# A change to a kernel

A Trainium2 kernel in raw Bass. Each change is traced through the code before it is run; then its result is given, and at the end why.

## The inputs

From the reference program:

~~~python
kernel_name = 'mk_decoder_postln_d1_seqx_r4_8e2ea2'
~~~

The reference program's inputs, by name, type and shape:

~~~text
x: float32 [32, 256, 256]
ctx_1024: float32 [32, 77, 256]
L0_attn_w_qkv: float32 [256, 768]
L0_attn_b_qkv: float32 [768]
L0_attn_w_proj: float32 [256, 256]
L0_attn_b_proj: float32 [256]
L0_xattn_w_q: float32 [256, 1024]
L0_xattn_w_k: float32 [256, 1024]
L0_xattn_w_v: float32 [256, 1024]
L0_xattn_w_o: float32 [1024, 256]
L0_ffn_k0: bool [512, 1024]
L0_ffn_k1: bool [1024, 1024]
L0_ffn_k2: bool [1024, 256]
L0_ffn_s0: float32 []
L0_ffn_s1: float32 []
L0_ffn_s2: float32 []
~~~

## The kernel

This version passes the check below. Parts that the changes do not touch are left out, as marked.

~~~python
from contextlib import ExitStack
import concourse.bass as bass
from concourse import mybir
F32 = mybir.dt.float32
F32R = mybir.dt.float32r
F16 = mybir.dt.float16
BF16 = mybir.dt.bfloat16
U8 = mybir.dt.uint8
ALU = mybir.AluOpType
ACT = mybir.ActivationFunctionType
AX_X = mybir.AxisListType.X
P = 128
# ... lines 13 to 15 left out
def nth(i, per, k):
    return i * per + k
def decoder_layer(nc, x, ctx, w_qkv, b_qkv, w_proj, b_proj, w_q, w_k, w_v, w_o, k0, k1, k2, s0, s1, s2, out):
    B, S, D = x.shape
    SK = ctx.shape[1]
    H = 16
    HD = D // H
    XD = w_q.shape[1] // H
    F = k1.shape[0]
    KD = D // P
    TB = S // P
    NP = H // 2
    KX = w_q.shape[1] // P
    KF = F // P
# ... lines 30 to 37 stand in the diff
    with ExitStack() as stack:
        def sb(name, shape, dt):
            return stack.enter_context(nc.sbuf_tensor(name, shape, dt))
        def sem(name):
            return stack.enter_context(nc.semaphore(name))
        wqkv_h = sb("wqkv_h", [P, KD, 3 * D], F32R)
        wqkv_l = sb("wqkv_l", [P, KD, 3 * D], F32R)
        wp_h = sb("wp_h", [P, KD, D], F32R)
        wp_l = sb("wp_l", [P, KD, D], F32R)
# ... lines 47 to 50 left out
        wo_h = sb("wo_h", [P, KX, D], F32R)
        wo_l = sb("wo_l", [P, KX, D], F32R)
        w0 = sb("w0", [P, KD, F], F16)
        w1 = sb("w1", [P, KF, F], F16)
        w2 = sb("w2", [P, KF, D], F16)
        bias_qk = sb("bias_qk", [P, 2 * KD], F32)
        bias_v = sb("bias_v", [P, TB, D], F32)
        bias_p = sb("bias_p", [P, TB, D], F32)
# ... lines 59 to 62 left out
        minus_half = sb("minus_half", [P, TB], F32)
        scal = sb("scal", [P, 3], F32)
        sgn = sb("sgn", [P, 2], F32)
        tmp2 = sb("tmp2", [P, 2], F32)
        ffn_coef = sb("ffn_coef", [P, 4], F32)
        x_in = sb("x_in", [P, TB, D], F32)
        xb = sb("xb", [P, TB, D], F32)
        xt_h = sb("xt_h", [P, KD, S], F32R)
        xt_l = sb("xt_l", [P, KD, S], F32R)
        low = sb("low", [P, KX, S], F32R)
        q2_l = low
        high = sb("high", [P, KX, S], F32R)
        q2_h = high
        q_st = sb("q_st", [P, NP, S], F32R)
        k_st = sb("k_st", [P, NP, S], F32R)
        v = sb("v", [P, TB, H, 2 * HD], F32)
        probs = sb("probs", [P, 4, 512], F32)
        probs_flat = probs[:].rearrange("p a b -> p (a b)")
        pr = probs_flat[:, 0:2 * 768].rearrange("p (n a b) -> p n a b", n=2, a=2)
        qk_h = probs_flat[:, 0:4 * S].bitcast(F32R).rearrange("p (m t) -> p m t", m=4)
        qk_l = probs_flat[:, 4 * S:8 * S].bitcast(F32R).rearrange("p (m t) -> p m t", m=4)
# ... lines 84 to 91 left out
        o2 = sb("o2", [P, KX, S], F32)
# ... lines 93 to 99 left out
        r0_h = sb("r0_h", [P, KF, S], F16)
        r0_l = sb("r0_l", [P, KF, S], F16)
        r1_h = sb("r1_h", [P, KF, S], F16)
        r1_l = sb("r1_l", [P, KF, S], F16)
        y3 = sb("y3", [P, TB, D], F32)
# ... lines 105 to 116 left out
        ps = stack.enter_context(nc.psum_tensor("ps", [P, 8, 512], F32))
        w_in = [sem(f"w_in{n}") for n in range(4)]
        wkv_in = sem("wkv_in")
        kb_in = sem("kb_in")
        small_in = sem("small_in")
# ... lines 122 to 128 left out
        const_pool = sem("const_pool")
        const_dve = sem("const_dve")
        w_high = sem("w_high")
        w_low = sem("w_low")
        w_bin = sem("w_bin")
        coef = sem("coef")
        pe_xt, pe_qk, pe_v, pe_x2t, pe_ct, pe_k2, pe_v2 = (sem("pe_" + n) for n in "xt qk v x2t ct k2 v2".split())
        pe_sq, pe_mt, pe_st, pe_pv, pe_pj, pe_x1t = (sem("pe_" + n) for n in "sq mt st pv pj x1t".split())
        pe_q2, pe_sq2, pe_mt2, pe_st2, pe_pv2, pe_iv, pe_wo = (
            sem("pe_" + n) for n in "q2 sq2 mt2 st2 pv2 iv wo".split())
        pe_z0, pe_z1, pe_z2 = (sem("pe_" + n) for n in "z0 z1 z2".split())
        a_xt, a_qk, a_x2t, a_ct, a_k2, a_v2, a_nm, a_p, a_o, a_oh, a_x1t, a_q2, a_nm2, a_p2, a_o2, a_ih, a_o2h, a_r0, a_r1, a_y3 = (
            sem("a_" + n) for n in "xt qk x2t ct k2 v2 nm p o oh x1t q2 nm2 p2 o2 ih o2h r0 r1 y3".split())
        d_xt, d_qk, d_v, d_x2t, d_k2, d_mx, d_rc, d_on, d_ol, d_y1, d_x1, d_x1t, d_q2, d_mx2, d_is, d_il = (
            sem("d_" + n) for n in "xt qk v x2t k2 mx rc on ol y1 x1 x1t q2 mx2 is il".split())
        d_o2, d_o2l, d_y2, d_x2, d_r0, d_r1, d_y3, d_out = (
            sem("d_" + n) for n in "o2 o2l y2 x2 r0 r1 y3 out".split())
# ... lines 146 to 154 left out
        def column_pieces(n, stage, dst):
            if n:
                return [(stage, dst[:])]
            pieces = [(stage[:, :, 2 * D:], dst[:, :, 2 * D:])]
            for kk in range(KD):
                for m in range(2 * KD):
                    src = stage[:, kk, (m // 2) * D:(m // 2 + 1) * D].rearrange("p (n e d) -> p e d n", e=2, d=HD)
                    pieces.append((src[:, m % 2], dst[:, kk, m * P:(m + 1) * P].rearrange("p (d n) -> p d n", n=NP)))
            return pieces
        qk_d = nc.dram_tensor("qk_scratch", [2, P, 2 * KD, S], F32, kind="Internal").ap()
        qk_saved = sem("qk_saved")
# ... lines 166 to 177 stand in the diff
            sp.dma_start(x_in[:], x[0].rearrange("(b p) d -> p b d", p=P)).then_inc(x_loaded, 16)
            sp.dma_start(c_in[:], ctx[0]).then_inc(c_loaded, 16)
            sp.dma_start(stage_qkv, w_qkv.rearrange("(k p) n -> p k n", p=P)).then_inc(w_in[0], 16)
            sp.dma_start(stage_p, w_proj.rearrange("(k p) n -> p k n", p=P)).then_inc(w_in[1], 16)
            for m in range(2 * KD):
                src = b_qkv[(m // 2) * D:(m // 2 + 1) * D].rearrange("(p e d) -> e d p", e=2, d=HD)[m % 2]
                sp.dma_start(bias_qk[:, m:m + 1], src, allow_slow_non_contiguous=True).then_inc(small_in, 16)
            for b in range(TB):
                sp.dma_start(bias_v[:, b, :], b_qkv[2 * D:3 * D].partition_broadcast(P)).then_inc(small_in, 16)
                sp.dma_start(bias_p[:, b, :], b_proj.partition_broadcast(P)).then_inc(small_in, 16)
            for n, s in enumerate((s0, s1, s2)):
# ... lines 189 to 202 stand in the diff
                sp.wait_ge(pe_ct, nth(j, 1, 0))
                sp.dma_start(x_in[:], x_rows[bass.ds(j * S, S), :].rearrange("(b p) d -> p b d", p=P))\
                  .then_inc(x_loaded, 16)
                sp.dma_start(c_in[:], ctx_rows[bass.ds(j * SK, SK), :]).then_inc(c_loaded, 16)
            def head_stacks(j):
                sp.wait_ge(a_qk, nth(j, 4, 4))
                sp.dma_start(qk_d[0], qk_h.bitcast(F32)).then_inc(qk_saved, 16)
                sp.wait_ge(d_qk, nth(j, 4, 4))
                sp.dma_start(qk_d[1], qk_l.bitcast(F32)).then_inc(qk_saved, 16)
                sp.wait_ge(qk_saved, nth(j, 32, 32))
                for dst, at, both, one, done in ((q_st, 0, HD, 0, q_stacked), (k_st, KD, 0, 2 * HD, k_stacked)):
                    for e in range(2):
                        src = qk_d[:, :, at + e, :].rearrange("a (d p) t -> (a d) p t", p=NP)
                        r = 64 * e + both
                        sp.dma_start(dst[r:r + 2 * HD, :, :].bitcast(F32), src).then_inc(done, 16)
                        r = 64 * e + one
                        sp.dma_start(dst[r:r + HD, :, :].bitcast(F32), src[0:HD]).then_inc(done, 16)
            def stack_max(j):
                sp.wait_ge(a_nm, nth(j, 1, 1))
                sp.wait_ge(q_stacked, nth(j, 64, 64))
                for e in range(2):
                    sp.dma_start(q_st[64 * e + ROW_M:64 * e + ROW_M + 1, :, :].bitcast(F32),
                                 neg_max[e::2, :].bitcast(F32)).then_inc(max_stacked, 16)
            def attention(i, g, more=True):
                if more:
                    load(i + 1)
                for m in range(KD):
                    sp.wait_ge(a_o, nth(i, 2, m + 1))
                    for part, dst in ((1, s_c), (0, o_c)):
                        for e in range(2):
                            sp.dma_start(dst[64 * e:64 * e + 64, m, :], o_raw[part::2, 2 * m + e, :])\
                              .then_inc(o_packed[m], 16)
                if g is not None:
# ... lines 236 to 238 left out
                    stack_max(i + 1)
            def store(f):
                sp.wait_ge(d_out, nth(f, 2, 2))
# ... lines 242 to 247 stand in the diff
            with sp.Fori(2, B - 1) as i:
                attention(i, i - 2)
            attention(B - 1, B - 3, more=False)
            store(B - 2)
            store(B - 1)
            sp.wait_ge(stored, 16 * B)
        @block.gpsimd
        def _(pool):
            pool.memset(ident[:], 0.0).then_inc(const_pool, 1)
            pool.memset(causal[:], 0.0).then_inc(const_pool, 1)
            pool.memset(head_row[:].bitcast(F32), 1.0).then_inc(const_pool, 1)
            pool.wait_ge(const_pool, 3)
            pool.affine_select(out=ident[:], in_=ident[:], compare_op=ALU.not_equal, fill=1.0, base=0,
                               pattern=[[-1, P]], channel_multiplier=1).then_inc(const_pool, 1)
            for c in (0, 2):
                tri = causal[:, c * P:(c + 1) * P]
                pool.affine_select(out=tri, in_=tri, compare_op=ALU.is_ge, fill=MASKED, base=0,
                                   pattern=[[-1, P]], channel_multiplier=1).then_inc(const_pool, 1)
            pool.affine_select(out=head_row[:], in_=head_row[:], compare_op=ALU.is_equal, fill=0.0, base=0,
                               pattern=[[-1, 4], [-32, 4], [0, SK + 1]], channel_multiplier=1).then_inc(const_pool, 1)
            pool.memset(minus_half[:], -0.5).then_inc(const_pool, 1)
            pool.memset(sum_col[:], 0.0).then_inc(const_pool, 1)
            pool.wait_ge(const_pool, 9)
            for g in range(4):
                pool.memset(sum_col[:, g, g:g + 1], 1.0).then_inc(const_pool, 1)
            pool.memset(sum_col[:, 0, 4:32], 1.0).then_inc(const_pool, 1)
            pool.wait_ge(const_pool, 14)
            pool.wait_ge(small_in, 16 * 11)
            def biased(j):
                pool.wait_ge(x_loaded, nth(j, 16, 16))
                pool.tensor_tensor(xb[:], x_in[:], bias_p[:], ALU.add).then_inc(g_xb, 1)
            def attention(i, f, g, more=True):
                for n in range(NP):
# ... lines 281 to 285 left out
                    if n == 0 and f is not None:
                        inverse_deviation(1, f)
                    if n == 6 and g is not None:
# ... lines 289 to 292 left out
            def inverse_deviation(n, i):
                pool.wait_ge(d_ag[n], nth(i, 2, 2))
                pool.sem_inc(passed_pool, 1)
                pool.tensor_scalar(var_eps[:, n, :], mv[:, n, :, 1], EPS, None, ALU.add).then_inc(g_ve[n], 1)
# ... lines 297 to 301 left out
            with pool.Fori(2, B - 1) as i:
                attention(i, i - 1, i - 2)
            attention(B - 1, B - 2, B - 3, more=False)
            inverse_deviation(1, B - 1)
            inverse_deviation(2, B - 2)
# ... lines 307 to 319 stand in the diff
            def transposed_x(j):
                act.wait_ge(pe_xt, nth(j, 1, 1))
                act.activation(xt_h[:], ps[:, 4, :], ACT.Copy).then_inc(a_xt, 1)
# ... lines 323 to 330 left out
            def cross_keys(j, n):
                act.wait_ge(pe_k2, nth(j, 2, n + 1))
                src = ps[:, 4 + n, :].rearrange("p (m t) -> p m t", m=4)
                for e in range(2):
                    act.activation(kbd_h[64 * e:64 * e + 64, 4 * n:4 * n + 4, e, 0:SK],
                                   src[64 * e:64 * e + 64, :, 0:SK], ACT.Copy).then_inc(a_k2, 1)
# ... lines 337 to 343 left out
            def residual(f, first_f):
# ... lines 345 to 347 left out
                act.activation(y3[:], x2[:], ACT.Copy).then_inc(a_y3, 1)
            def attention(i, first, f, first_f=False, more=True):
                for n in range(NP):
# ... lines 351 to 353 left out
                    b = 4 + 2 * (n % 2)
                    act.activation(pr[:, n % 2, :, :], ps[:, b:b + 2, P:512], ACT.Exp, scale=SELF_SCALE)\
                       .then_inc(a_p, 1)
# ... lines 357 to 363 stand in the diff
                        m = n // (NP - 1)
# ... lines 365 to 377 stand in the diff
                act.wait_ge(d_on, nth(i, 2, 2))
# ... lines 379 to 397 stand in the diff
                    if u < 4:
                        for e in range(2):
                            act.wait_ge(pe_st2, nth(i, 8, 2 * u + e + 1))
                            if u >= 2:
                                act.wait_ge(pe_pv2, nth(i, 4, u - 1))
                            act.activation(probs[0:SK, 2 * (u % 2) + e, :], ps[0:SK, 4 + 2 * (u % 2) + e, :],
# ... lines 404 to 406 left out
                    if u >= 1:
                        act.wait_ge(pe_pv2, nth(i, 4, u))
                        act.activation(o2[:, 2 * u - 2:2 * u, :], ps[:, 2, :], ACT.Copy).then_inc(a_o2, 1)
# ... lines 410 to 413 left out
                for u in range(4):
# ... lines 415 to 417 left out
                    act.activation(high[:, 2 * u:2 * u + 2, :], o2[:, 2 * u:2 * u + 2, :], ACT.Copy)\
                       .then_inc(a_o2h, 1)
                if more:
                    cross_values(i + 1)
# ... lines 422 to 432 stand in the diff
            attention(1, False, 0, first_f=True)
            with act.Fori(2, B - 1) as i:
                attention(i, False, i - 1)
# ... lines 436 to 485 stand in the diff
                    dve.wait_ge(d_bn[n], nth(i, 2, b + 1))
                    dve.sem_inc(passed_dve, 1)
                    dve.bn_aggr(mv[:, n, b, :], stats[:, n, b, :]).then_inc(d_ag[n], 1)
            def layer_norm_apply(n, dst, y, done, i):
                dve.wait_ge(g_rs[n], nth(i, 1, 1))
                for b in range(TB):
                    dve.tensor_scalar(dst[:, b, :], y[:, b, :], mv[:, n, b, 0:1], rstd[:, n, b:b + 1],
                                      ALU.subtract, ALU.mult).then_inc(done, 1)
            def relu_low(bank, r_h, r_l, high_done, done, f, u):
                dve.wait_ge(high_done, nth(f, 4, u + 1))
                dve.scalar_tensor_tensor(r_l[:, 2 * u:2 * u + 2, :], ps[:, bank, :].rearrange("p (a t) -> p a t", a=2),
# ... lines 497 to 503 stand in the diff
                    if not (isinstance(i, int) and i == 0 and k < 4):
                        dve.wait_ge(d_mx, nth(i, 2 * H, k - 3))
                    dve.sem_inc(passed_dve, 1)
                    dve.tensor_tensor_reduce(out=junk[:, h % 2, b * P:b * P + width], in0=ps[:, bank, keys],
                                             in1=causal[:, b * P:b * P + width], scale=1.0, scalar=LOWEST,
                                             op0=ALU.add, op1=ALU.max, accum_out=row_max[:, b, h:h + 1])\
                       .then_inc(d_mx, 1)
            def transposed_x(j):
                dve.wait_ge(a_xt, nth(j, 1, 1))
                dve.tensor_tensor(xt_l[:].rearrange("p a b -> p (a b)"), ps[:, 4, :],
                                  xt_h[:].rearrange("p a b -> p (a b)").bitcast(F32), ALU.subtract).then_inc(d_xt, 1)
            def queries_keys(j, m):
                dve.wait_ge(a_qk, nth(j, 4, 2 * (m // 2) + 2))
                dve.scalar_tensor_tensor(qk_l[:, m, :], ps[:, 6 + m // 2, (m % 2) * S:(m % 2 + 1) * S],
                                         bias_qk[:, m:m + 1], qk_h[:, m, :].bitcast(F32),
                                         ALU.add, ALU.subtract).then_inc(d_qk, 1)
            def self_values(j):
                dve.wait_ge(pe_v, nth(j, 1, 1))
                dve.tensor_tensor(v[:, :, :, 0::2].rearrange("p b h d -> p (b h) d"),
                                  ps[:, 5, :].rearrange("p (m d) -> p m d", d=HD),
                                  bias_v[:].rearrange("p b (h d) -> p (b h) d", d=HD), ALU.add).then_inc(d_v, 1)
            def self_output(i, m):
# ... lines 526 to 528 left out
                dve.tensor_tensor(o_c[:, m, :], o_c[:, m, :], s_c[:, m, :], ALU.mult).then_inc(d_on, 1)
            def self_output_low(i, m):
                dve.wait_ge(a_oh, nth(i, 2, m + 1))
                dve.tensor_tensor(o_l[:, m, :], o_c[:, m, :], o_h[:, m, :].bitcast(F32), ALU.subtract).then_inc(d_ol, 1)
            def cross_keys(j, n):
                for e in range(2):
                    dve.wait_ge(a_k2, nth(j, 4, 2 * n + e + 1))
                    rows = slice(64 * e, 64 * e + 64)
                    dve.tensor_tensor(k2_l[rows, 4 * n:4 * n + 4, 0:SK],
                                      ps[:, 4 + n, :].rearrange("p (m t) -> p m t", m=4)[rows, :, 0:SK],
                                      kbd_h[rows, 4 * n:4 * n + 4, e, 0:SK].bitcast(F32), ALU.subtract)\
                       .then_inc(d_k2, 1)
            def attention(i, first, f, g, more=True):
# ... lines 542 to 564 stand in the diff
                    for m in range(4):
                        queries_keys(i + 1, m)
                    self_values(i + 1)
                dve.wait_ge(pe_pj, nth(i, 1, 1))
                dve.tensor_tensor(x1[:].rearrange("p a b -> p (a b)"), ps[:, 4, :],
                                  xb[:].rearrange("p a b -> p (a b)"), ALU.add).then_inc(d_y1, 1)
# ... lines 571 to 580 stand in the diff
                for u in range(5):
                    if u < 4:
                        dve.wait_ge(a_q2, nth(i, 4, u + 1))
                        dve.tensor_tensor(q2_l[:, 2 * u:2 * u + 2, :].rearrange("p a b -> p (a b)"), ps[:, 6 + u % 2, :],
                                          q2_h[:, 2 * u:2 * u + 2, :].rearrange("p a b -> p (a b)").bitcast(F32),
                                          ALU.subtract).then_inc(d_q2, 1)
                    if u >= 1:
                        for t in (2 * u - 2, 2 * u - 1):
                            dve.wait_ge(pe_sq2, nth(i, KX, t + 1))
                            at = 64 * (t % 2) + t // 2
                            dve.tensor_reduce(row_max2[:, :, at:at + 33:32],
# ... lines 592 to 598 stand in the diff
                    cross_keys(i + 1, 0)
                dve.wait_ge(pe_pv2, nth(i, 4, 4))
                dve.reciprocal(inv_s, ps[:, 3, 0:S]).then_inc(d_is, 1)
                dve.wait_ge(a_ih, nth(i, 1, 1))
                dve.tensor_tensor(inv_l[:], inv_s, inv_h[:].bitcast(F32), ALU.subtract).then_inc(d_il, 1)
                for u in range(5):
                    if u < 4:
                        dve.wait_ge(pe_iv, nth(i, 4, u + 1))
                        dve.wait_ge(a_o2, nth(i, 4, u + 1))
                        o2u = o2[:, 2 * u:2 * u + 2, :].rearrange("p a b -> p (a b)")
                        dve.tensor_tensor(o2u, o2u, ps[:, 2 + u % 2, :], ALU.mult).then_inc(d_o2, 1)
                    if u == 1 and more:
                        cross_keys(i + 1, 1)
                    if u >= 1:
                        dve.wait_ge(a_o2h, nth(i, 4, u))
                        dve.tensor_tensor(low[:, 2 * u - 2:2 * u, :], o2[:, 2 * u - 2:2 * u, :],
                                          high[:, 2 * u - 2:2 * u, :].bitcast(F32), ALU.subtract).then_inc(d_o2l, 1)
                dve.wait_ge(pe_wo, nth(i, 1, 1))
                dve.tensor_tensor(x2[:], ps[:, 6:8, 0:D], x1[:], ALU.add).then_inc(d_y2, 1)
                dve.wait_ge(d_y2, nth(i, 1, 1))
                layer_norm_stats(1, x2, i)
            def transposed_x2(f):
# ... lines 621 to 642 stand in the diff
            attention(1, False, 0, None)
            with dve.Fori(2, B - 1) as i:
# ... lines 645 to 666 stand in the diff
                        last = pe.transpose(ps[:, bank, kk * S + b * P:kk * S + (b + 1) * P],
                                            src[:, b, kk * P:(kk + 1) * P], ident[:])
                last.then_inc(done, 1)
            def weights_by_tokens(dst, w_h, w_l, cols, a_h, a_l, low_ready=None):
                for n, (w, a) in enumerate(((w_h, a_h), (w_l, a_h), (w_h, a_l))):
                    if n == 2 and low_ready:
                        pe.wait_ge(*low_ready)
                    for kk in range(KD):
                        last = pe.matmul(dst, w[:, kk, cols], a[:, kk, :], start=kk == 0 and n == 0,
                                         stop=kk == KD - 1 and n == 2)
                return last
            def tokens_by_weights(dst, a_h, a_l, b, w_h, w_l, cols):
                rows = slice(b * P, (b + 1) * P)
                for n, (a, w) in enumerate(((a_h, w_h), (a_h, w_l), (a_l, w_h))):
                    for kk in range(KD):
                        last = pe.matmul(dst, a[:, kk, rows], w[:, kk, cols], start=kk == 0 and n == 0,
                                         stop=kk == KD - 1 and n == 2)
                return last
            def layer0(f, m):
                u = m // 2
                if m == 0:
                    pe.wait_ge(a_x2t, nth(f, 1, 1))
                if m >= 4 and m % 2 == 0:
                    pe.wait_ge(d_r0, nth(f, 4, u - 1))
                for half, x2t in enumerate((x2t_h, x2t_l)):
# ... lines 692 to 698 stand in the diff
            def layer1(f, q):
                m, part = q // 4, q % 4
                u = m // 2
                if q < 4:
                    pe.wait_ge(d_r0, nth(f, 4, max(q + 1, 3)))
                if q == 8:
                    pe.wait_ge(d_r0, nth(f, 4, 4))
# ... lines 706 to 712 stand in the diff
                    last.then_inc(pe_z1, 1)
            def layer2(f, b, blocks=range(KF)):
                if b == 0 and blocks[0] == 0:
                    pe.wait_ge(d_r1, nth(f, 4, 4))
                rows = slice(b * P, (b + 1) * P)
                for kk in blocks:
                    pe.matmul(ps[:, b, 0:D], r1_h[:, kk, rows], w2[:, kk, :], start=kk == 0, stop=False)
                    last = pe.matmul(ps[:, b, 0:D], r1_l[:, kk, rows], w2[:, kk, :], start=False, stop=kk == KF - 1)
                if kk == KF - 1:
                    last.then_inc(pe_z2, 1)
            def transposed_x2(f):
                pe.wait_ge(d_x2, nth(f, 2, 2))
                transposes(x2, 0, f, pe_x2t)
            def scores_by_query(i, h):
                if h >= 2:
# ... lines 728 to 734 stand in the diff
                if n >= 2:
                    pe.wait_ge(a_p, nth(i, NP, n - 1))
                for e in range(2):
                    rows = slice(64 * e, 64 * e + KST)
                    for kb in (1, 0):
                        last = pe.matmul(ps[:, 4 + 2 * (n % 2) + e, (1 - kb) * S:(2 - kb) * S],
                                         k_st[rows, n, kb * P:(kb + 1) * P], q_st[rows, n, :], start=True, stop=True)
                last.then_inc(pe_st, 1)
            def values(i, n):
                pe.wait_ge(g_p, nth(i, NP, n + 1))
                for e in range(2):
# ... lines 746 to 748 left out
                    rows = slice(32 * j, 32 * j + 32)
                    pe.matmul(ps[rows, 2 + g // 2, c:c + S], v[:, 0, h, :], pr[:, n % 2, e, P:3 * P],
                              start=True, stop=False)
                    last = pe.matmul(ps[rows, 2 + g // 2, c + P:c + S], v[:, 1, h, :], pr[:, n % 2, e, 0:P],
                                     start=False, stop=True)
                last.then_inc(pe_pv, 1)
            def cross_scores_by_query(i, t):
                if t >= 2:
                    pe.wait_ge(d_mx2, nth(i, KX, t - 1))
                for b in range(TB):
# ... lines 759 to 761 left out
            def cross_scores_by_key(i, u, between):
                if u >= 2:
                    pe.wait_ge(a_p2, nth(i, 8, 2 * u - 2))
                for e in range(2):
                    rows = slice(64 * e, 64 * e + 64)
                    for t in (2 * u, 2 * u + 1):
                        dst = ps[0:SK, 4 + 2 * (u % 2) + e, (t % 2) * S:(t % 2 + 1) * S]
                        pe.matmul(dst, kbd_h[:, t, e, 0:SK], q2_h[:, t, :], start=True, stop=False)
                        pe.matmul(dst, kbd_h[:, t, e, 0:SK], q2_l[:, t, :], start=False, stop=False)
                        pe.matmul(dst, k2_l[rows, t, 0:SK], q2_h[rows, t, :], start=False, stop=False)
                        last = pe.matmul(dst, head_row[:, t // 2, 2 * (t % 2) + e, 0:SK], neg_max2[:],
# ... lines 773 to 815 left out
            def spread_inverse(i, u):
                if u >= 2:
                    pe.wait_ge(d_o2, nth(i, 4, u - 1))
                for t in (2 * u, 2 * u + 1):
                    dst = ps[:, 2 + u % 2, (t % 2) * S:(t % 2 + 1) * S]
                    seam = (2 * t + 1) * (SK + 1)
                    pair = head_row[:].rearrange("p u j k -> p (u j k)")[:, seam - XD:seam + XD]
                    pe.matmul(dst, pair, inv_h[:], start=True, stop=False)
                    last = pe.matmul(dst, pair, inv_l[:], start=False, stop=True)
                last.then_inc(pe_iv, 1)
            def cross_keys(j, n, step):
                if n == 0 and step == 0:
                    pe.wait_ge(a_ct, nth(j, 1, 1))
                m, kk = 4 * n + step // 2, step % 2
                last = pe.matmul(ps[:, 4 + n, (m % 4) * P:(m % 4) * P + SK], wk[:, kk, m * P:(m + 1) * P],
                                 ct[:, kk, 0:SK], start=kk == 0, stop=kk == KD - 1)
                if step == 7:
                    last.then_inc(pe_k2, 1)
            def cross_values_of(j, n, kk):
                last = pe.matmul(ps[0:SK, n, :], ct[:, kk, 0:SK], wv[:, kk, n * 512:(n + 1) * 512],
                                 start=kk == 0, stop=kk == KD - 1)
                if kk == KD - 1:
                    last.then_inc(pe_v2, 1)
            def transposed_max(j):
                pe.wait_ge(d_k2, nth(j, 4, 2))
                for b in range(TB):
                    last = pe.transpose(ps[0:H, 4, b * P:(b + 1) * P], row_max[:, b, :], ident[:])
                last.then_inc(pe_mt, 1)
            def layer1_until(f, q0, q1):
                if f is not None:
# ... lines 846 to 850 left out
            def attention(i, f, g, more=True):
# ... lines 852 to 855 left out
                for n in range(NP + 1):
                    if n == 1 and f is not None:
# ... lines 858 to 860 left out
                    if n == 3 and f is not None:
                        if g is not None:
                            pe.wait_ge(d_y3, nth(g, 2, 1))
# ... lines 864 to 870 stand in the diff
                        transposed_inputs(i + 1)
                    if n >= 5 and f is not None:
                        layer0(f, n - 5)
                    if n >= 1:
                        values(i, n - 1)
                if f is not None:
# ... lines 877 to 882 left out
                if f is not None:
# ... lines 884 to 892 left out
                for b in range(TB):
                    last = tokens_by_weights(ps[:, 4, b * D:(b + 1) * D], o_h, o_l, b, wp_h, wp_l, slice(0, D))
# ... lines 895 to 918 left out
                pe.wait_ge(d_mx2, nth(i, KX, KX))
# ... lines 920 to 929 left out
                def between():
                    h = next(heads)
                    if h < 2 and f is not None:
                        pe.wait_ge(d_r1, nth(f, 4, 3 + h))
# ... lines 934 to 960 left out
                for t in range(KX):
                    if t % 2 == 0:
                        pe.wait_ge(a_o2h, nth(i, 4, t // 2 + 1))
                    for n, (a, w) in enumerate(((high, wo_h), (high, wo_l), (low, wo_h))):
                        if t % 2 == 0 and n == 2:
                            pe.wait_ge(d_o2l, nth(i, 4, t // 2 + 1))
                        for b in range(TB):
                            last = pe.matmul(ps[:, 6 + b, 0:D], a[:, t, b * P:(b + 1) * P], w[:, t, :],
# ... lines 969 to 974 stand in the diff
            queries_keys(0, 1)
# ... lines 976 to 981 stand in the diff
            pe.wait_ge(k_stacked, 64)
            for h in range(H):
                scores_by_query(0, h)
            pe.wait_ge(d_mx, 2 * H)
            transposed_max(0)
# ... lines 987 to 992 stand in the diff
                attention(i, i - 1, i - 2)
            attention(B - 1, B - 2, B - 3, more=False)
            for b in range(TB):
                layer2(B - 2, b)
            pe.wait_ge(d_y3, nth(B - 2, 2, 1))
            transposed_x2(B - 1)
            pe.wait_ge(d_y3, nth(B - 2, 2, 2))
            for m in range(KF):
                layer0(B - 1, m)
            layer1_until(B - 1, 0, 4 * KF)
            for b in range(TB):
                layer2(B - 1, b)
# ... lines 1005 to 1023 left out
~~~

## The check

Each version is built for the chip and then run in the instruction-level simulator with its race detector on. The run must end, and the outputs must be finite and agree with the reference within bounds. A version can fail by a data race, a semaphore race, a deadlock, NaN or inf, wrong values, a read of memory that it has not written, or a refusal by the build. The simulator fills memory that was never written with NaN and refuses most reads of bytes that still belong to an earlier tile. The race detector takes semaphore waits and drains, with what follows from them, as order. Queue order serves between TensorE's matmuls and transposes, except in the row-tile case below; on another engine it does not order a compute instruction's write after an earlier compute instruction's read, whatever the distance. It also counts as data races, when nothing orders them, two engines on one PSUM bank and 32-partition quadrant, reads included; two matmuls from different row tiles of one tiling mode into one bank and quadrant; and two Pool instructions in which different Q7 cores both read or both write the same 16 partitions, the cores being counted from each operand's start partition. A wait on an engine's compute instruction covers its earlier compute instructions. Most reads of SBUF or PSUM bytes last written under another tensor's name are refused, padding included.

## Change 1, to the kernel above

~~~diff
--- before.py
+++ after.py
@@ -30,8 +30,6 @@
     R1_SCALE = 1.0 / 16
     SELF_SCALE = float(HD) ** -0.5
     CROSS_SCALE = float(XD) ** -0.5
-    L0_BANK = (1, 0, 1, 0)
-    L1_BANK = (1, 0, 1, 0)
     ROW_M = 3 * HD
     KST = ROW_M + 1
     NQ = D // HD // 2
@@ -166,12 +164,13 @@
         block = stack.enter_context(nc.Block())
         kb0 = r0_h[:].rearrange("p a b -> p (a b)").bitcast(U8).rearrange("p (k n) -> p k n", k=2 * KD)
         kb2 = r0_l[:].rearrange("p a b -> p (a b)").bitcast(U8)[:, 0:KF * D].rearrange("p (k n) -> p k n", k=KF)
-        kb1 = probs[:].rearrange("p a b -> p (a b)").bitcast(U8).rearrange("p (k n) -> p k n", k=KF)
+        kb1 = [half[:].rearrange("p a b -> p (a b)").bitcast(U8).rearrange("p (k n) -> p k n", k=KF // 2)
+               for half in (r1_h, r1_l)]
         o2_flat = o2[:].rearrange("p a b -> p (a b)")
         stage_qkv = o2_flat[:, 0:KD * 3 * D].rearrange("p (k n) -> p k n", k=KD)
         stage_p = o2_flat[:, KD * 3 * D:].rearrange("p (k n) -> p k n", k=KD)
         stage_q = o2_flat.rearrange("p (k n) -> p k n", k=KD)
-        stage_o = probs_flat.rearrange("p (k n) -> p k n", k=KX)
+        stage_o = o2[:]
         split = ((stage_qkv, wqkv_h, wqkv_l), (stage_p, wp_h, wp_l), (stage_q, wq_h, wq_l), (stage_o, wo_h, wo_l))
         @block.sync
         def _(sp):
@@ -189,14 +188,12 @@
                 sp.dma_start(scal[:, n:n + 1], s.partition_broadcast(P)).then_inc(small_in, 16)
             sp.dma_start(kb0, k0.rearrange("(k p) n -> p k n", p=P)).then_inc(kb_in, 16)
             sp.dma_start(kb2, k2.rearrange("(k p) n -> p k n", p=P)).then_inc(kb_in, 16)
-            sp.dma_start(kb1, k1.rearrange("(k p) n -> p k n", p=P)).then_inc(kb_in, 16)
+            for n in range(2):
+                sp.dma_start(kb1[n], k1[n * F // 2:(n + 1) * F // 2].rearrange("(k p) n -> p k n", p=P)).then_inc(kb_in, 16)
             sp.dma_start(wk[:], w_k.rearrange("(k p) n -> p k n", p=P)).then_inc(wkv_in, 16)
             sp.dma_start(wv[:], w_v.rearrange("(k p) n -> p k n", p=P)).then_inc(wkv_in, 16)
             sp.wait_ge(w_low, 2)
             sp.dma_start(stage_q, w_q.rearrange("(k p) n -> p k n", p=P)).then_inc(w_in[2], 16)
-            sp.wait_ge(w_bin, 2)
-            sp.dma_start(stage_o, w_o.rearrange("(k p) n -> p k n", p=P)).then_inc(w_in[3], 16)
-            sp.wait_ge(w_low, 4)
             def load(j):
                 sp.wait_ge(pe_xt, nth(j, 1, 0))
                 sp.wait_ge(g_xb, nth(j, 1, 0))
@@ -242,6 +239,8 @@
                 sp.dma_start(out_rows[bass.ds(f * S, S), :].rearrange("(b p) d -> p b d", p=P), y3[:])\
                   .then_inc(stored, 16)
             head_stacks(0)
+            sp.wait_ge(w_low, 3)
+            sp.dma_start(stage_o, w_o.rearrange("(k p) n -> p k n", p=P)).then_inc(w_in[3], 16)
             stack_max(0)
             attention(0, None)
             attention(1, None)
@@ -307,13 +306,12 @@
             inverse_deviation(2, B - 1)
         @block.scalar
         def _(act):
-            for n, (stage, high_part, _) in enumerate(split):
+            def split_high(n):
+                stage, high_part, _ = split[n]
                 act.wait_ge(w_in[n], 16)
-                pieces = column_pieces(n, stage, high_part)
-                for src, dst in pieces:
+                for src, dst in column_pieces(n, stage, high_part):
                     last = act.activation(dst, src, ACT.Copy)
                 last.then_inc(w_high, 1)
-            act.wait_ge(small_in, 16 * 11)
             def relu(bank, r_h, pe_z, done, f, u):
                 act.wait_ge(pe_z, nth(f, 4, u + 1))
                 act.activation(r_h[:, 2 * u:2 * u + 2, :], ps[:, bank, :], ACT.Relu).then_inc(done, 1)
@@ -357,7 +355,7 @@
                     if n == 3 and not first:
                         transposed_x2(f)
                     if n == 6 and not first:
-                        relu(L0_BANK[0], r0_h, pe_z0, a_r0, f, 0)
+                        relu(0, r0_h, pe_z0, a_r0, f, 0)
                     if n == NP - 1 and more:
                         transposed_x(i + 1)
                     if n in (5, NP - 1):
@@ -365,13 +363,13 @@
                         act.wait_ge(pe_pv, nth(i, NP, 4 * m + 4))
                         act.activation(o_raw[:, 2 * m:2 * m + 2, :], ps[:, 2 + m, :], ACT.Copy).then_inc(a_o, 1)
                 if not first:
-                    relu(L0_BANK[1], r0_h, pe_z0, a_r0, f, 1)
-                if not first:
-                    relu(L0_BANK[2], r0_h, pe_z0, a_r0, f, 2)
+                    relu(1, r0_h, pe_z0, a_r0, f, 1)
+                if not first:
+                    relu(0, r0_h, pe_z0, a_r0, f, 2)
                 act.wait_ge(d_on, nth(i, 2, 1))
                 act.activation(o_h[:, 0, :], o_c[:, 0, :], ACT.Copy).then_inc(a_oh, 1)
                 if not first:
-                    relu(L0_BANK[3], r0_h, pe_z0, a_r0, f, 3)
+                    relu(1, r0_h, pe_z0, a_r0, f, 3)
                 if more:
                     queries_keys(i + 1, 0)
                     queries_keys(i + 1, 1)
@@ -379,19 +377,19 @@
                 act.activation(o_h[:, 1, :], o_c[:, 1, :], ACT.Copy).then_inc(a_oh, 1)
                 if not first:
                     residual(f, first_f)
-                    relu(L1_BANK[0], r1_h, pe_z1, a_r1, f, 0)
-                    relu(L1_BANK[1], r1_h, pe_z1, a_r1, f, 1)
+                    relu(0, r1_h, pe_z1, a_r1, f, 0)
+                    relu(1, r1_h, pe_z1, a_r1, f, 1)
                 act.wait_ge(pe_x1t, nth(i, 1, 1))
                 act.activation(xt_h[:], ps[:, 3, :], ACT.Copy).then_inc(a_x1t, 1)
                 for u in range(4):
                     act.wait_ge(pe_q2, nth(i, 4, u + 1))
                     act.activation(q2_h[:, 2 * u:2 * u + 2, :], ps[:, 6 + u % 2, :], ACT.Copy).then_inc(a_q2, 1)
                     if u == 2 and not first:
-                        relu(L1_BANK[2], r1_h, pe_z1, a_r1, f, 2)
+                        relu(0, r1_h, pe_z1, a_r1, f, 2)
                 act.wait_ge(pe_mt2, nth(i, 1, 1))
                 act.activation(neg_max2[:], ps[:, 2, 0:S], ACT.Copy, scale=-1.0).then_inc(a_nm2, 1)
                 if not first:
-                    relu(L1_BANK[3], r1_h, pe_z1, a_r1, f, 3)
+                    relu(1, r1_h, pe_z1, a_r1, f, 3)
                 if more:
                     act.wait_ge(qk_saved, nth(i + 1, 32, 32))
                 for u in range(5):
@@ -422,11 +420,16 @@
             def transposed_x2(f):
                 act.wait_ge(pe_x2t, nth(f, 1, 1))
                 act.activation(x2t_h[:], ps[:, 0, :], ACT.Copy).then_inc(a_x2t, 1)
+            split_high(0)
+            split_high(1)
             transposed_x(0)
+            act.wait_ge(small_in, 16 * 11)
             queries_keys(0, 0)
             queries_keys(0, 1)
             cross_keys(0, 0)
             cross_keys(0, 1)
+            split_high(2)
+            split_high(3)
             negated_max(0)
             cross_values(0)
             attention(0, True, None)
@@ -436,50 +439,25 @@
             attention(B - 1, False, B - 2, more=False)
             transposed_x2(B - 1)
             for u in range(4):
-                relu(L0_BANK[u], r0_h, pe_z0, a_r0, B - 1, u)
+                relu(u % 2, r0_h, pe_z0, a_r0, B - 1, u)
             residual(B - 1, False)
             for u in range(4):
-                relu(L1_BANK[u], r1_h, pe_z1, a_r1, B - 1, u)
+                relu(u % 2, r1_h, pe_z1, a_r1, B - 1, u)
         @block.vector
         def _(dve):
             dve.memset(k_st[:].bitcast(F32), 1.0).then_inc(const_dve, 1)
             dve.memset(v[:], 1.0).then_inc(const_dve, 1)
             dve.memset(kbd_h[:].bitcast(F32), 0.0).then_inc(const_dve, 1)
             dve.memset(row_max2[:], 0.0).then_inc(const_dve, 1)
-            dve.wait_ge(small_in, 16 * 11)
-            dve.tensor_scalar(tmp2[:], scal[:, 0:2], 0.0, None, ALU.is_lt).then_inc(coef, 1)
-            dve.wait_ge(coef, 1)
-            dve.scalar_tensor_tensor(sgn[:], scal[:, 0:2], 0.0, tmp2[:], ALU.is_gt, ALU.subtract).then_inc(coef, 1)
-            dve.wait_ge(coef, 2)
-            dve.tensor_scalar(ffn_coef[:, 0:1], sgn[:, 0:1], 2.0, None, ALU.mult).then_inc(coef, 1)
-            dve.tensor_scalar(ffn_coef[:, 1:2], sgn[:, 1:2], 2.0 * R1_SCALE, None, ALU.mult).then_inc(coef, 1)
-            dve.tensor_scalar(ffn_coef[:, 2:3], sgn[:, 1:2], -R1_SCALE, None, ALU.mult).then_inc(coef, 1)
-            dve.tensor_tensor(tmp2[:], scal[:, 0:2], sgn[:], ALU.mult).then_inc(coef, 1)
-            dve.wait_ge(coef, 6)
-            dve.scalar_tensor_tensor(ffn_coef[:, 3:4], tmp2[:, 0:1], tmp2[:, 1:2], scal[:, 2:3],
-                                     ALU.mult, ALU.mult).then_inc(coef, 1)
-            dve.wait_ge(coef, 7)
-            dve.tensor_scalar(ffn_coef[:, 3:4], ffn_coef[:, 3:4], 4.0 / R1_SCALE, None, ALU.mult).then_inc(coef, 1)
             def split_low(n):
                 stage, high_part, low_part = split[n]
                 dve.wait_ge(w_high, n + 1)
                 for (src, dst), (_, top) in zip(column_pieces(n, stage, low_part), column_pieces(n, stage, high_part)):
                     last = dve.tensor_tensor(dst, src, top.bitcast(F32), ALU.subtract)
                 last.then_inc(w_low, 1)
-            split_low(0)
-            split_low(1)
-            dve.wait_ge(kb_in, 16 * 3)
-            dve.tensor_tensor(w0[:], kb0[:, 0:KD, :], kb0[:, KD:2 * KD, :], ALU.subtract).then_inc(w_bin, 1)
-            dve.tensor_scalar(w1[:], kb1, ffn_coef[:, 1:2], ffn_coef[:, 2:3], ALU.mult, ALU.add).then_inc(w_bin, 1)
-            dve.tensor_scalar(w2[:], kb2, 2.0, -1.0, ALU.mult, ALU.add).then_inc(w_bin, 1)
-            dve.wait_ge(w_bin, 1)
-            dve.tensor_scalar(w0[:], w0[:], ffn_coef[:, 0:1], None, ALU.mult).then_inc(w_bin, 1)
-            split_low(2)
-            split_low(3)
-            dve.wait_ge(const_pool, 14)
-            dve.wait_ge(const_dve, 4)
-            dve.wait_ge(coef, 8)
             def layer_norm_stats(n, y, i):
+                if n == 2:
+                    dve.wait_ge(d_y3, nth(i, 2, 2))
                 for b in range(TB):
                     dve.bn_stats(stats[:, n, b, :], y[:, b, :]).then_inc(d_bn[n], 1)
                 for b in range(TB):
@@ -497,7 +475,7 @@
                                          0.0, r_h[:, 2 * u:2 * u + 2, :], ALU.max, ALU.subtract).then_inc(done, 1)
             def self_max(i, h):
                 dve.wait_ge(pe_sq, nth(i, H, h + 1))
-                bank = 1 - h % 2
+                bank = h % 2
                 for b, keys in enumerate((slice(0, P), slice(S, 2 * S))):
                     k = 2 * h + b
                     width = (b + 1) * P
@@ -542,23 +520,25 @@
                 if not first:
                     layer_norm_apply(1, x2, x2, d_x2, f)
                 if g is not None:
-                    ffn_sum(g)
+                    ffn_sum(g, 0)
                 if not first:
                     transposed_x2(f)
                 if g is not None:
+                    ffn_sum(g, 1)
+                    layer_norm_stats(2, y3, g)
                     ffn_norm(g)
                 if not first:
-                    relu_low(L0_BANK[0], r0_h, r0_l, a_r0, d_r0, f, 0)
+                    relu_low(0, r0_h, r0_l, a_r0, d_r0, f, 0)
                 if more:
                     transposed_x(i + 1)
                 if not first:
-                    relu_low(L0_BANK[1], r0_h, r0_l, a_r0, d_r0, f, 1)
+                    relu_low(1, r0_h, r0_l, a_r0, d_r0, f, 1)
                 self_output(i, 0)
                 if not first:
-                    relu_low(L0_BANK[2], r0_h, r0_l, a_r0, d_r0, f, 2)
+                    relu_low(0, r0_h, r0_l, a_r0, d_r0, f, 2)
                 self_output_low(i, 0)
                 if not first:
-                    relu_low(L0_BANK[3], r0_h, r0_l, a_r0, d_r0, f, 3)
+                    relu_low(1, r0_h, r0_l, a_r0, d_r0, f, 3)
                 self_output(i, 1)
                 self_output_low(i, 1)
                 if more:
@@ -571,10 +551,10 @@
                 dve.wait_ge(d_y1, nth(i, 1, 1))
                 layer_norm_stats(0, x1, i)
                 if not first:
-                    relu_low(L1_BANK[0], r1_h, r1_l, a_r1, d_r1, f, 0)
+                    relu_low(0, r1_h, r1_l, a_r1, d_r1, f, 0)
                 layer_norm_apply(0, x1, x1, d_x1, i)
                 if not first:
-                    relu_low(L1_BANK[1], r1_h, r1_l, a_r1, d_r1, f, 1)
+                    relu_low(1, r1_h, r1_l, a_r1, d_r1, f, 1)
                 dve.wait_ge(a_x1t, nth(i, 1, 1))
                 dve.tensor_tensor(xt_l[:].rearrange("p a b -> p (a b)"), ps[:, 3, :],
                                   xt_h[:].rearrange("p a b -> p (a b)").bitcast(F32), ALU.subtract).then_inc(d_x1t, 1)
@@ -592,7 +572,7 @@
                                               ps[:, 4 + t % 2, :].rearrange("p (b e k) -> p b e k", b=2, e=2)[:, :, :, 0:SK],
                                               AX_X, ALU.max).then_inc(d_mx2, 1)
                     if u >= 3 and not first:
-                        relu_low(L1_BANK[u - 1], r1_h, r1_l, a_r1, d_r1, f, u - 1)
+                        relu_low((u - 1) % 2, r1_h, r1_l, a_r1, d_r1, f, u - 1)
                 if more:
                     for h in range(H):
                         self_max(i + 1, h)
@@ -621,22 +601,48 @@
                 dve.wait_ge(a_x2t, nth(f, 1, 1))
                 dve.tensor_tensor(x2t_l[:].rearrange("p a b -> p (a b)"), ps[:, 0, :],
                                   x2t_h[:].rearrange("p a b -> p (a b)"), ALU.subtract).then_inc(d_x2t, 1)
-            def ffn_sum(f):
+            def ffn_sum(f, b):
                 dve.wait_ge(a_y3, nth(f, 1, 1))
-                for b in range(TB):
-                    dve.wait_ge(pe_z2, nth(f, 2, b + 1))
-                    dve.scalar_tensor_tensor(y3[:, b, :], ps[:, b, 0:D], ffn_coef[:, 3:4], y3[:, b, :],
-                                             ALU.mult, ALU.add).then_inc(d_y3, 1)
-                dve.wait_ge(d_y3, nth(f, 2, 2))
-                layer_norm_stats(2, y3, f)
+                dve.wait_ge(pe_z2, nth(f, 2, b + 1))
+                dve.scalar_tensor_tensor(y3[:, b, :], ps[:, b, 0:D], ffn_coef[:, 3:4], y3[:, b, :],
+                                         ALU.mult, ALU.add).then_inc(d_y3, 1)
             def ffn_norm(f):
                 layer_norm_apply(2, y3, y3, d_out, f)
+            split_low(0)
+            split_low(1)
+            dve.wait_ge(const_dve, 4)
             transposed_x(0)
+            dve.wait_ge(small_in, 16 * 11)
+            dve.tensor_scalar(tmp2[:], scal[:, 0:2], 0.0, None, ALU.is_lt).then_inc(coef, 1)
+            dve.wait_ge(coef, 1)
+            dve.scalar_tensor_tensor(sgn[:], scal[:, 0:2], 0.0, tmp2[:], ALU.is_gt, ALU.subtract).then_inc(coef, 1)
+            dve.wait_ge(coef, 2)
+            dve.tensor_scalar(ffn_coef[:, 0:1], sgn[:, 0:1], 2.0, None, ALU.mult).then_inc(coef, 1)
+            dve.tensor_scalar(ffn_coef[:, 1:2], sgn[:, 1:2], 2.0 * R1_SCALE, None, ALU.mult).then_inc(coef, 1)
+            dve.tensor_scalar(ffn_coef[:, 2:3], sgn[:, 1:2], -R1_SCALE, None, ALU.mult).then_inc(coef, 1)
+            dve.tensor_tensor(tmp2[:], scal[:, 0:2], sgn[:], ALU.mult).then_inc(coef, 1)
+            dve.wait_ge(coef, 6)
+            dve.scalar_tensor_tensor(ffn_coef[:, 3:4], tmp2[:, 0:1], tmp2[:, 1:2], scal[:, 2:3],
+                                     ALU.mult, ALU.mult).then_inc(coef, 1)
+            dve.wait_ge(coef, 7)
+            dve.tensor_scalar(ffn_coef[:, 3:4], ffn_coef[:, 3:4], 4.0 / R1_SCALE, None, ALU.mult).then_inc(coef, 1)
+            dve.wait_ge(coef, 8)
             for m in range(4):
                 queries_keys(0, m)
             self_values(0)
             cross_keys(0, 0)
             cross_keys(0, 1)
+            dve.wait_ge(kb_in, 16 * 4)
+            dve.tensor_tensor(w0[:], kb0[:, 0:KD, :], kb0[:, KD:2 * KD, :], ALU.subtract).then_inc(w_bin, 1)
+            for n in range(2):
+                dve.tensor_scalar(w1[:, n * KF // 2:(n + 1) * KF // 2, :], kb1[n], ffn_coef[:, 1:2], ffn_coef[:, 2:3],
+                                  ALU.mult, ALU.add).then_inc(w_bin, 1)
+            dve.tensor_scalar(w2[:], kb2, 2.0, -1.0, ALU.mult, ALU.add).then_inc(w_bin, 1)
+            dve.wait_ge(w_bin, 1)
+            dve.tensor_scalar(w0[:], w0[:], ffn_coef[:, 0:1], None, ALU.mult).then_inc(w_bin, 1)
+            split_low(2)
+            split_low(3)
+            dve.wait_ge(const_pool, 14)
             for h in range(H):
                 self_max(0, h)
             attention(0, True, None, None)
@@ -645,22 +651,23 @@
                 attention(i, False, i - 1, i - 2)
             attention(B - 1, False, B - 2, B - 3, more=False)
             layer_norm_apply(1, x2, x2, d_x2, B - 1)
-            ffn_sum(B - 2)
+            ffn_sum(B - 2, 0)
             transposed_x2(B - 1)
+            ffn_sum(B - 2, 1)
+            layer_norm_stats(2, y3, B - 2)
             ffn_norm(B - 2)
             for u in range(4):
-                relu_low(L0_BANK[u], r0_h, r0_l, a_r0, d_r0, B - 1, u)
+                relu_low(u % 2, r0_h, r0_l, a_r0, d_r0, B - 1, u)
             for u in range(4):
-                relu_low(L1_BANK[u], r1_h, r1_l, a_r1, d_r1, B - 1, u)
-            ffn_sum(B - 1)
+                relu_low(u % 2, r1_h, r1_l, a_r1, d_r1, B - 1, u)
+            ffn_sum(B - 1, 0)
+            ffn_sum(B - 1, 1)
+            layer_norm_stats(2, y3, B - 1)
             ffn_norm(B - 1)
         @block.tensor
         def _(pe):
             pe.wait_ge(const_pool, 14)
             pe.wait_ge(const_dve, 4)
-            pe.wait_ge(w_low, 4)
-            pe.wait_ge(wkv_in, 32)
-            pe.wait_ge(w_bin, 4)
             def transposes(src, bank, i, done):
                 for kk in range(KD):
                     for b in range(TB):
@@ -692,7 +699,7 @@
                     if m == 0 and half == 1:
                         pe.wait_ge(d_x2t, nth(f, 1, 1))
                     for kk in range(KD):
-                        last = pe.matmul(ps[:, L0_BANK[u], (m % 2) * S:(m % 2 + 1) * S], w0[:, kk, m * P:(m + 1) * P],
+                        last = pe.matmul(ps[:, u % 2, (m % 2) * S:(m % 2 + 1) * S], w0[:, kk, m * P:(m + 1) * P],
                                          x2t[:, kk, :], start=half == 0 and kk == 0, stop=half == 1 and kk == KD - 1)
                 if m % 2:
                     last.then_inc(pe_z0, 1)
@@ -706,7 +713,7 @@
                 if q % 8 == 0 and u >= 2:
                     pe.wait_ge(d_r1, nth(f, 4, u - 1))
                 for kk in (2 * part, 2 * part + 1):
-                    dst = ps[:, L1_BANK[u], (m % 2) * S:(m % 2 + 1) * S]
+                    dst = ps[:, u % 2, (m % 2) * S:(m % 2 + 1) * S]
                     pe.matmul(dst, w1[:, kk, m * P:(m + 1) * P], r0_h[:, kk, :], start=kk == 0, stop=False)
                     last = pe.matmul(dst, w1[:, kk, m * P:(m + 1) * P], r0_l[:, kk, :], start=False, stop=kk == KF - 1)
                 if q % 8 == 7:
@@ -728,7 +735,7 @@
                     pe.wait_ge(d_mx, nth(i, 2 * H, 2 * (h - 1)))
                 rows = slice(64 * (h % 2), 64 * (h % 2) + ROW_M)
                 for b in range(TB):
-                    last = pe.matmul(ps[:, 1 - h % 2, b * S:(b + 1) * S], q_st[rows, h // 2, b * P:(b + 1) * P],
+                    last = pe.matmul(ps[:, h % 2, b * S:(b + 1) * S], q_st[rows, h // 2, b * P:(b + 1) * P],
                                      k_st[rows, h // 2, :], start=True, stop=True)
                 last.then_inc(pe_sq, 1)
             def scores_by_key(i, n):
@@ -864,7 +871,7 @@
                         transposed_x2(f)
                     if n < 4 and g is not None:
                         layer2(g, n // 2, range(4 * (n % 2), 4 * (n % 2) + 4))
-                    if n == 5 and g is not None:
+                    if n == 7 and g is not None:
                         pe.wait_ge(d_y3, nth(g, 2, 2))
                     if n == NP and more:
                         pe.wait_ge(a_p, nth(i, NP, NP - 1))
@@ -969,6 +976,7 @@
                                              start=t == 0 and n == 0, stop=t == KX - 1 and n == 2)
                 last.then_inc(pe_wo, 1)
             transposed_inputs(0)
+            pe.wait_ge(w_low, 1)
             pe.wait_ge(a_xt, 1)
             pe.wait_ge(d_xt, 1)
             queries_keys(0, 0)
@@ -976,6 +984,7 @@
             pe.wait_ge(a_ct, 1)
             self_values(0)
             pe.wait_ge(d_v, 1)
+            pe.wait_ge(wkv_in, 32)
             for step in range(16):
                 cross_keys(0, step // 8, step % 8)
             pe.wait_ge(q_stacked, 64)
@@ -987,6 +996,8 @@
             for n in range(2):
                 for kk in range(KD):
                     cross_values_of(0, n, kk)
+            pe.wait_ge(w_low, 4)
+            pe.wait_ge(w_bin, 5)
             attention(0, None, None)
             attention(1, 0, None)
             with pe.Fori(2, B - 1) as i:
~~~

### Trace

1. The diff, hunk by hunk.
 - The tables `L0_BANK` and `L1_BANK`, (1, 0, 1, 0), go. Layer 0, layer 1, `relu` and `relu_low` use `u % 2`, banks 0, 1, 0, 1.
 - `kb1` moves from `probs` to two halves in `r1_h` and `r1_l`. `stage_o` moves from `probs` to `o2`.
 - Sync: two k1 DMAs, so `kb_in` totals 64. The w_o load moves behind `head_stacks(0)` and `w_low` 3.
 - Scalar: weight splits become `split_high(n)`, interleaved with the first input; the `small_in` wait moves.
 - Vector: coefficients, splits and binarising are reordered; `w_bin` totals 5; `ffn_sum` is split per `b`, with `transposed_x2` between the halves; `self_max` uses bank `h % 2`.
 - Tensor: the opening waits on `w_low` 4, `wkv_in` and `w_bin` 4 are spread out; scores use bank `h % 2`; the `d_y3` wait moves from n == 5 to n == 7.

2. Staging sizes. S = D = 256 and KD = 2 follow from `range(16)` steps and two-block slices; F = 1024, KF = KX = 8. `r1_h` holds 8·256·2 = 4096 bytes per partition; half of k1 is 4 blocks × 1024 = 4096. `o2` holds 8·256 = 2048 fp32, and `stage_o` is [P, 8, 256]. Both fit exactly.

3. Does the w_o load overwrite `o2` while `stage_q` is still read? `split_low(2)` waits `w_high` 3 (so the scalar reads are done) and then increments `w_low` to 3, which sync waits for. Vector increments `w_low` alone, in order. Closed.

4. Can the start deadlock? Sync issues `stage_q` after `w_low` 2, then `head_stacks(0)` needs `a_qk` 4 and `d_qk` 4. Scalar reaches `queries_keys(0, 0)` after `split_high(0)`, `split_high(1)` and `transposed_x(0)`, none needing w_o. Vector does its four `queries_keys` before `split_low(2)`. Scalar's `split_high(2)` needs `w_in[2]`, already issued; `split_high(3)` needs w_o, which needs `split_low(2)`. Vector's `cross_keys(0, n)` needs `a_k2`, which scalar gives before `split_high(2)`. PE's cross keys need `wkv_in` 32, from early DMAs. No cycle.

5. Waits removed with the opening of PE. `queries_keys(0, …)` reads `wqkv_h` and `wqkv_l`; `w_low` 1 covers both through `w_high` 1. The first attention follows `w_low` 4 and `w_bin` 5. The `w_bin` count is 1 (w0) + 2 (w1) + 1 (w2) + 1 (w0 scaled) = 5. The `kb_in` wait is 64 for four DMAs. `r0_h` and `r1_h` are first written by `relu` in `attention(1)`, after `pe_z0`, itself behind `w_bin` 5, so `kb0` and `kb1` have been read by then. The kbd_h memset precedes the scalar writes through `pe.wait_ge(const_dve, 4)`.

6. Self scores. Row tile 64·(h % 2) now writes bank `h % 2`; the two row tiles keep separate banks. `between` waits `d_r1` 3 + h: h = 0 goes to bank 0, last held by layer 1's u = 2 (`d_r1` 3), and h = 1 to bank 1, u = 3 (`d_r1` 4). Consistent.

7. Layer 1 after layer 0. At q < 4 the wait is `d_r0` at least 3; u = 0 takes bank 0, whose last layer-0 reader is u = 2, the third increment. At q == 8, u = 1 takes bank 1 and `d_r0` is 4. Consistent.

8. Bank 1 from layer 2 to layer 0. Layer 2's b = 1 fills bank 1; `ffn_sum(g, 1)` reads it and brings `d_y3` to 2. Layer 0's m = 2 first writes bank 1 at n = 7, where the wait on `d_y3` 2 now stands. That move fits the swap.

9. Bank 0 from `transposed_x2` to layer 0. PE's `transposes(x2, 0, f, pe_x2t)` fills bank 0 at n == 3. Two readers follow: scalar's `act.activation(x2t_h[:], ps[:, 0, :], ACT.Copy).then_inc(a_x2t, 1)`, and then vector's `dve.tensor_tensor(x2t_l[:]..., ps[:, 0, :], ...).then_inc(d_x2t, 1)`, which itself begins with `dve.wait_ge(a_x2t, ...)`. Question: does layer 0 wait for both before writing bank 0?

10. `layer0(f, 0)` runs at n = 5. For m = 0: `pe.wait_ge(a_x2t, nth(f, 1, 1))`, then half 0 starts. The `d_x2t` wait is guarded by `if m == 0 and half == 1`. So with half = 0, kk = 0 and kk = 1, PE issues two matmuls into `ps[:, u % 2, 0:256]` with u = 0: bank 0, all 128 partitions. The former bank was 1, so half 0 could overlap vector's read of bank 0. Now `a_x2t` releases both the vector read of all 512 columns of bank 0 and the matmul with start=True into columns 0:256.

11. Could another wait order them? Take `attention(1, 0, None)`: f = 0, g is None, so neither the `d_y3` wait at n == 3 nor the one at n == 7 exists. `scores_by_key` waits on `a_p`, and scalar's `a_p` increments up to n = 5 do not depend on `d_x2t`. `values(i, n - 1)` comes after `layer0` in the body, so by n = 5 PE has waited for `g_p` 4 at most; pool's printed vector-dependent work for f at n == 0 concerns `d_ag[1]`, which precedes `transposed_x2`. The printed lines between the transposes and `layer0` contain no vector wait reaching `d_x2t`. The omitted lines just ahead of n == 3 come before the transposes at n == 3, but run again at n = 4 and 5, after them, where `scores_by_key` waits on `a_p` as above.

12. In a middle trip, `attention(2, 1, 0)`: at n == 3 PE waits `d_y3` value 1, which is `ffn_sum(g, 0)`, ahead of vector's `transposed_x2`. The `d_y3` 2 increment now follows `transposed_x2` on vector and would cover the read, but it is waited for at n == 7, after n = 5 and 6. Pool's g work at n == 6 is too late as well. The hole is open there too.

13. In the tail, `transposed_x2(B - 1)` is followed by `pe.wait_ge(d_y3, nth(B - 2, 2, 2))` before layer 0. Vector runs `transposed_x2(B - 1)` before `ffn_sum(B - 2, 1)`, so that wait covers the read. The tail closes; the attention trips do not.

14. Consequence. The Trainium skill's PSUM page states that a TensorE write and a VectorE read of one bank and quadrant at once collide, and that nothing arbitrates them. Here the columns overlap as well. No lack of order depends on luck: the detector needs only the missing wait.

15. `layer_norm_stats(2, …)` waits for `d_y3` 2 before reading `y3`, so the split `ffn_sum` is sound there.

16. Weighing. The start-up rearrangement, staging moves and score banks hold. Layer 0's first half in bank 0 is unordered against vector's read for `x2t_l`, first in `attention(1, 0, None)`. No deadlock or build objection is met earlier on the printed lines. The forecast is a data race on PSUM bank 0.

Verdict before the run: it fails with a data race (chance of passing: 5 in 100).

### Result

The version failed with a data race.

~~~text
PsumBankConflict: PSUM bank conflict (core 0): PE WRITE(ps) and the earlier DVE READ(ps) both use PSUM bank 0, partitions 0-31, and nothing orders them: the earlier instruction is DVE instruction #221 and engine PE is only synchronized with DVE instructions through #220.
Prior Instruction I-1481 : DVE TensorTensor wait:S[a_x2t]>=1 out=[dt.float16@x2t_l_set:[[512, 128], [1, 512]]] in=[dt.float32@ps_set:[[4096, 128], [1, 512]], dt.float16@x2t_h_set:[[512, 128], [1, 512]]] op=AluOpType.subtract  update:S[d_x2t]++1
Current Instruction I-3012 :  PE Matmult wait:S[a_x2t]>=1 out=[dt.float32@ps_set:[[4096, 128], [1, 256]]] in=[dt.float16@x2t_h_set:[[512, 128], [1, 256]], dt.float16@w0_set:[[2048, 128], [1, 128]]] start_tensor_calc=True stop_tensor_calc=False tile_size=(128, 128) tile_position=(0, 0) 
~~~

## Trying a fix

Step 10 found this fault: DVE #221 is vector's `x2t_l` subtraction reading bank 0, and the PE Matmult is `layer0` m = 0, half 0, ordered only through #220 by `a_x2t`. Its `d_x2t` wait must precede half 0; the new bank order can then stay.

~~~diff
--- before.py
+++ after.py
@@ -697,5 +697,5 @@
                     pe.wait_ge(d_r0, nth(f, 4, u - 1))
                 for half, x2t in enumerate((x2t_h, x2t_l)):
-                    if m == 0 and half == 1:
+                    if m == 0 and half == 0:
                         pe.wait_ge(d_x2t, nth(f, 1, 1))
                     for kk in range(KD):
~~~

The wait on `d_x2t` now stands before the first matmul into bank 0, in every trip and in the tail, and covers vector's read. No deadlock is added: vector's subtraction needs only the transposes, scalar's copy and vector work already due before half 1. Later bank 0 and bank 1 reuse follows `d_r0`, `d_r1`, `d_y3`, `d_mx` and `a_v2`. The remaining risk is a second fault in the rearranged start, partly behind left-out lines. Chance of passing: 87 in 100.

The patched version passed the check.

The run confirms that `d_x2t` before half 0 clears the report; the patched version was not run on a chip. It cures the fault and gives up only the overlap of half 0's two matmuls with vector's subtraction; no other place shows the slip. On "ordered only through #220 by `a_x2t`": PE's own `pe.wait_ge(d_x2, nth(f, 2, 2))` already reaches the vector work just before the subtraction. No run tested a start-up hunk alone.

## Why change 1 failed

The rule is on the Trainium skill's PSUM page: a TensorE write and a VectorE read of one bank and quadrant at once raise `PSUM_COLLISION`, and colliding reads return wrong data. A chip would be exposed whenever the two overlap; the columns overlap too, so `x2t_l` could also take layer 0's sums. Before the change, `L0_BANK` put half 0 in bank 1, away from that read.

The trace in hindsight. The forecast was right and the cause is the one reported. Steps 9 to 11 decided it: the `d_x2t` wait guarded by half == 1, and no other wait found in `attention(1, 0, None)`. The message settles the doubt over left-out lines in step 11 for the reported pair. Step 12's middle trip was not reached by the failing run, though there `d_y3` value 1 comes before the vector read and value 2 is awaited only at n == 7. Step 13's tail closes as stated. The patched version passes, which bears out steps 4 to 8 as a whole, though no run tested them singly. Recounted: 4096 bytes for each k1 half, `w_bin` 5, `kb_in` 64, 2048 fp32 in `o2`.

To carry over. When a change moves a matmul's output to another PSUM bank, list every access by another engine, read or write, that may still be under way in that bank and quadrant, and check that the first matmul there is ordered after each, by a wait on it or by what follows from another wait; an order that holds only before the matmul that consumes the reader's result is too late.
